# A change to a kernel

A Trainium2 kernel in Tile for eight cores. Each change is traced through the code before it is run; then its result is given, and at the end why.

## The inputs

From the reference program:

~~~python
kernel_name = 'mk_seq_preln_d1_jaxref_r8_8239ca'
~~~

The reference program's inputs, by name, type and shape, before any split over the cores:

~~~text
L0_attn_x: bfloat16 [4, 1024, 128]
L0_attn_wq: bfloat16 [1, 128, 128]
L0_attn_wk: bfloat16 [1, 128, 128]
L0_attn_wv: bfloat16 [1, 128, 128]
L0_attn_wo: bfloat16 [1, 128, 128]
L0_ffn_gate_weight: bfloat16 [8, 128]
L0_ffn_W1: bfloat16 [8, 128, 512]
L0_ffn_b1: bfloat16 [8, 512]
L0_ffn_W2: bfloat16 [8, 512, 128]
L0_ffn_b2: bfloat16 [8, 128]
L0_ffn_Ws1: bfloat16 [128, 512]
L0_ffn_bs1: bfloat16 [512]
L0_ffn_Ws2: bfloat16 [512, 128]
L0_ffn_bs2: bfloat16 [128]
~~~

## The kernel

This version passes the check below.

~~~python
import numpy as np
import ml_dtypes
import concourse.bass as bass
import concourse.tile as tile
from concourse import mybir
from concourse.libnrt import PhysicalAddress, logical_to_physical_core_id
from concourse.replica_groups import get_dma_mask_from_physical
BF = mybir.dt.bfloat16
F32 = mybir.dt.float32
ALU = mybir.AluOpType
ACTF = mybir.ActivationFunctionType
AX = mybir.AxisListType
T, D, F, E = 1024, 128, 512, 8
NT = 4
TOPK = 8192.0
ROUNDS = 7
NEG = -1.0e30
def input_shard_spec():
    return {"L0_attn_x": (("core_a", "core_b"), None, None)}
def _consts():
    half = D // 2
    pos = np.arange(T, dtype=np.float32)[:, None]
    fr = np.power(np.float32(10000.0), -np.arange(half, dtype=np.float32) / half)[None, :]
    rad = (pos * fr).astype(np.float32)
    c = np.cos(rad).T
    s = np.sin(rad).T
    cos = np.concatenate([c, c], 0)
    sin = np.concatenate([s, s], 0)
    trig = np.concatenate([cos, sin], 1)
    per_h = []
    for h in range(2):
        own = np.concatenate([np.arange(j * 256 + h * 128, j * 256 + h * 128 + 128) for j in range(NT)])
        q = np.arange(128)[:, None]
        k = np.arange(256)[None, :]
        m = np.where(k <= q + 128 * h, 0.0, NEG)
        mt = np.concatenate([m[:, b * 128:(b + 1) * 128].T for b in range(2)], 1)
        per_h.append(np.concatenate([cos[:, own], sin[:, own], m, mt], 1))
    bf = ml_dtypes.bfloat16
    return np.eye(128).astype(bf), trig.astype(bf), np.stack(per_h).astype(bf)
def kernel(tc: tile.TileContext, ins: dict, outs: list) -> None:
    nc = tc.nc
    out = outs[0]
    x = ins["L0_attn_x"]
    eye_np, trig_np, perh_np = _consts()
    eye_d = nc.inline_tensor(eye_np, name="c_eye")
    trig_d = nc.inline_tensor(trig_np, name="c_trig")
    perh_d = nc.inline_tensor(perh_np, name="c_perh")
    from contextlib import ExitStack
    with ExitStack() as st:
        P = st.enter_context(tc.sbuf_pool(name="sb", bufs=1))
        PA = st.enter_context(tc.psum_pool(name="psA", bufs=3))
        PB = st.enter_context(tc.psum_pool(name="psB", bufs=2))
        def sb(shape, dt, name):
            return P.tile(shape, dt, name=name)
        def psA(dt=F32):
            n = 1024 if dt == F32 else 2048
            return PA.tile([128, n], dt, name="pa", tag="pa")
        def psB(dt=F32):
            n = 512 if dt == F32 else 1024
            return PB.tile([128, n], dt, name="pb", tag="pb")
        xk = sb([128, 8, D], BF, "xk")
        xv = x[0, :, :].rearrange("(t p) d -> p t d", p=128)
        nc.sync.dma_start(out=xk[:, 0:4, :], in_=xv[:, 0:4, :])
        nc.scalar.dma_start(out=xk[:, 4:8, :], in_=xv[:, 4:8, :])
        eye = sb([128, 128], BF, "eye")
        nc.gpsimd.dma_start(out=eye[:], in_=eye_d[:, :])
        w4 = sb([128, 4, D], BF, "w4")
        nc.sync.dma_start(out=w4[:, 0, :], in_=ins["L0_attn_wq"][0, :, :])
        nc.scalar.dma_start(out=w4[:, 1, :], in_=ins["L0_attn_wk"][0, :, :])
        nc.gpsimd.dma_start(out=w4[:, 2, :], in_=ins["L0_attn_wv"][0, :, :])
        nc.gpsimd.dma_start(out=w4[:, 3, :], in_=ins["L0_attn_wo"][0, :, :])
        trig = sb([128, 2, T], BF, "trig")
        nc.sync.dma_start(out=trig[:], in_=trig_d[:, :].rearrange("p (a t) -> p a t", a=2))
        perh = sb([128, 1536], BF, "perh")
        sp_pid = nc.sync.partition_id()
        h_sp = sp_pid % 2
        nc.sync.dma_start(out=perh[:], in_=perh_d[bass.ds(h_sp, 1), :, :].rearrange("o p f -> p (o f)"))
        xown = sb([128, NT, D], BF, "xown")
        xov = x[0, :, :].rearrange("(j hh p) d -> hh p j d", hh=2, p=128)
        nc.sync.dma_start(out=xown[:], in_=xov[bass.ds(h_sp, 1), :, :, :].rearrange("o p j d -> p (o j) d"))
        rows = sb([128, 128], BF, "rows")
        nc.gpsimd.memset(rows[:], 0.0)
        nc.gpsimd.dma_start(out=rows[0:32, :], in_=ins["L0_ffn_b1"][:, :].rearrange("e (c p) -> (e c) p", p=128))
        nc.gpsimd.dma_start(out=rows[32:36, :], in_=ins["L0_ffn_bs1"][:].rearrange("(c p) -> c p", p=128))
        nc.gpsimd.dma_start(out=rows[64:72, :], in_=ins["L0_ffn_gate_weight"][:, :])
        b2s = sb([8, D], BF, "b2s")
        nc.gpsimd.dma_start(out=b2s[:], in_=ins["L0_ffn_b2"][:, :])
        bs2s = sb([1, D], BF, "bs2s")
        nc.gpsimd.dma_start(out=bs2s[:], in_=ins["L0_ffn_bs2"][:].unsqueeze(0))
        W1 = sb([128, 9, F], BF, "W1")
        W2 = sb([128, 9, 4, D], BF, "W2")
        nc.sync.dma_start(out=W1[:, 8, :], in_=ins["L0_ffn_Ws1"][:, :])
        nc.sync.dma_start(out=W2[:, 8, :, :], in_=ins["L0_ffn_Ws2"][:, :].rearrange("(c p) d -> p c d", p=128))
        for a in range(0, 8, 4):
            nc.sync.dma_start(out=W1[:, a:a + 4, :], in_=ins["L0_ffn_W1"][a:a + 4, :, :].rearrange("e d f -> d e f"))
            nc.sync.dma_start(out=W2[:, a:a + 4, :, :].rearrange("p e c d -> p (e c) d"),
                              in_=ins["L0_ffn_W2"][a:a + 4, :, :].rearrange("e (c p) d -> p (e c) d", p=128))
        epst = sb([128, 1], F32, "epst")
        nc.vector.memset(epst[:], 1e-5)
        mhalf = sb([128, 4], F32, "mhalf")
        nc.vector.memset(mhalf[:], -0.5)
        phalf = sb([128, 1], F32, "phalf")
        nc.vector.memset(phalf[:], 0.5)
        ones = sb([128, 128], BF, "ones")
        nc.vector.memset(ones[:], 1.0)
        onesf = sb([128, 128], F32, "onesf")
        nc.gpsimd.memset(onesf[:], 1.0)
        ident32 = sb([128, 128], F32, "ident32")
        nc.gpsimd.tensor_copy(ident32[:], eye[:])
        recv = sb([128, 8, NT * D], BF, "recv")
        nc.gpsimd.memset(recv[:], 0.0)
        S = sb([128, 256], F32, "S")
        osb = sb([128, NT, D], BF, "osb")
        wqr = sb([128, 2, D], BF, "wqr")
        for i in range(2):
            nc.vector.tensor_scalar(wqr[:, i, 0:64], w4[:, i, 64:128], -1.0, None, ALU.mult)
            nc.vector.tensor_copy(wqr[:, i, 64:128], w4[:, i, 0:64])
        pt = psB(BF)
        nc.tensor.transpose(pt[:, 0:128], w4[:, 2, :], eye[:])
        wvT = sb([128, 128], BF, "wvT")
        nc.scalar.copy(wvT[:], pt[:, 0:128])
        pvo = psB()
        nc.tensor.matmul(pvo[:, 0:128], wvT[:], w4[:, 3, :], start=True, stop=True)
        wvo = sb([128, 128], BF, "wvo")
        nc.scalar.copy(wvo[:], pvo[:, 0:128])
        st1 = sb([128, 8, 6], F32, "st1")
        mv1 = sb([128, 8, 2], F32, "mv1")
        ln1 = sb([128, 8], F32, "ln1")
        rs1 = sb([128, 8], F32, "rs1")
        xn = sb([128, 8, D], BF, "xn")
        xnT = sb([128, T], BF, "xnT")
        kT = sb([128, T], BF, "kT")
        qT = sb([128, NT, 128], BF, "qT")
        V = sb([128, 8, 132], BF, "V")
        nc.gpsimd.memset(V[:], 1.0)
        h_pe = nc.tensor.partition_id() % 2
        tA = sb([128, 1024], BF, "tA")
        tB = sb([128, 1024], BF, "tB")
        tAq = sb([128, 512], BF, "tAq")
        tBq = sb([128, 512], BF, "tBq")
        for c in range(2):
            sl = slice(4 * c, 4 * c + 4)
            for t in range(4 * c, 4 * c + 4):
                nc.vector.bn_stats(st1[:, t, :], xk[:, t, :])
                nc.vector.bn_aggr(mv1[:, t, :], st1[:, t, :])
            nc.scalar.activation(ln1[:, sl], mv1[:, sl, 1], ACTF.Ln, bias=epst[:])
            nc.scalar.activation(rs1[:, sl], ln1[:, sl], ACTF.Exp, scale=-0.5)
            ptx = psB(BF)
            for t in range(4 * c, 4 * c + 4):
                nc.vector.tensor_scalar(xn[:, t, :], xk[:, t, :], mv1[:, t, 0:1], rs1[:, t:t + 1], ALU.subtract, ALU.mult)
                nc.tensor.transpose(ptx[:, (t % 4) * 128:(t % 4 + 1) * 128], xn[:, t, :], eye[:])
            cs = slice(c * 512, c * 512 + 512)
            nc.scalar.copy(xnT[:, cs], ptx[:, 0:512])
            pk = psA()
            nc.tensor.matmul(pk[:, 0:512], w4[:, 1, :], xnT[:, cs], start=True, stop=True)
            nc.tensor.matmul(pk[:, 512:1024], wqr[:, 1, :], xnT[:, cs], start=True, stop=True)
            nc.vector.tensor_tensor(tA[:, cs], pk[:, 0:512], trig[:, 0, cs], ALU.mult)
            nc.vector.tensor_tensor(tB[:, cs], pk[:, 512:1024], trig[:, 1, cs], ALU.mult)
            nc.vector.tensor_tensor(kT[:, cs], tA[:, cs], tB[:, cs], ALU.add)
            own = xnT[:, cs].rearrange("p (j hh q) -> p hh j q", hh=2, q=128)[:, bass.ds(h_pe, 1), :, :]
            own = own.rearrange("p o j q -> p (o j) q")
            pq = psA()
            nc.tensor.matmul(pq[:, 0:256].rearrange("p (j q) -> p j q", q=128), w4[:, 0, :], own, start=True, stop=True)
            nc.tensor.matmul(pq[:, 512:768].rearrange("p (j q) -> p j q", q=128), wqr[:, 0, :], own, start=True, stop=True)
            qs = slice(c * 256, c * 256 + 256)
            nc.vector.tensor_tensor(tAq[:, qs], pq[:, 0:256], perh[:, c * 256:c * 256 + 256], ALU.mult)
            nc.vector.tensor_tensor(tBq[:, qs], pq[:, 512:768], perh[:, 512 + c * 256:512 + c * 256 + 256], ALU.mult)
            nc.vector.tensor_tensor(qT[:, 2 * c:2 * c + 2, :].rearrange("p j q -> p (j q)"), tAq[:, qs], tBq[:, qs], ALU.add)
            pvv = psB()
            for b in range(4):
                nc.tensor.matmul(pvv[:, b * 128:(b + 1) * 128], xnT[:, (4 * c + b) * 128:(4 * c + b + 1) * 128], wvo[:], start=True, stop=True)
            nc.scalar.copy(V[:, 4 * c:4 * c + 4, 0:128], pvv[:].rearrange("p (b m) -> p b m", m=128))
        prow = psB(BF)
        nc.tensor.transpose(prow[:, 0:128], rows[:], eye[:])
        b1T = sb([128, 36], F32, "b1T")
        nc.scalar.copy(b1T[:], prow[:, 0:36])
        gwT = sb([128, 8], BF, "gwT")
        nc.scalar.copy(gwT[:], prow[:, 64:72])
        nmax = sb([128, NT], F32, "nmax")
        dg = sb([128, NT, 128], BF, "dg")
        x2 = sb([128, NT, D], F32, "x2")
        rc = sb([128, NT], F32, "rc")
        st2 = sb([128, NT, 6], F32, "st2")
        mv2 = sb([128, NT, 2], F32, "mv2")
        ve2 = sb([128, NT], F32, "ve2")
        rs2 = sb([128, NT], F32, "rs2")
        xn2 = sb([128, NT, D], BF, "xn2")
        PT = sb([128, NT, 1024], BF, "PT")
        xn2T = sb([128, NT * 128], BF, "xn2T")
        for j in range(NT):
            n = 256 * (j + 1)
            s_ps = psA()
            for k0 in range(0, n, 512):
                k1 = min(n, k0 + 512)
                last = k1 == n
                nc.tensor.matmul(s_ps[:, k0:k1], qT[:, j, :], kT[:, k0:k1], start=True, stop=not last)
            nc.tensor.matmul(s_ps[:, n - 256:n], eye[:], perh[:, 1024:1280], start=False, stop=True)
            nc.vector.tensor_reduce(nmax[:, j:j + 1], s_ps[:, 0:n], AX.X, ALU.max, negate=True)
            nc.vector.tensor_scalar(dg[:, j, :], eye[:], nmax[:, j:j + 1], None, ALU.mult)
            nb = 2 * (j + 1)
            t_ps = psA()
            for kb in range(nb):
                o = t_ps[:, kb * 128:(kb + 1) * 128]
                nc.tensor.matmul(o, kT[:, kb * 128:(kb + 1) * 128], qT[:, j, :], start=True, stop=False)
                if kb >= nb - 2:
                    i = kb - (nb - 2)
                    nc.tensor.matmul(o, eye[:], perh[:, 1280 + i * 128:1280 + (i + 1) * 128], start=False, stop=False)
                nc.tensor.matmul(o, ones[:], dg[:, j, :], start=False, stop=True)
            nc.scalar.activation(PT[:, j, 0:n], t_ps[:, 0:n], ACTF.Exp, scale=1.0 / 128.0)
            pv = psB()
            for kb in range(nb):
                nc.tensor.matmul(pv[:, 0:129], PT[:, j, kb * 128:(kb + 1) * 128], V[:, kb, 0:129], start=(kb == 0), stop=(kb == nb - 1))
            nc.vector.reciprocal(rc[:, j:j + 1], pv[:, 128:129])
            nc.vector.scalar_tensor_tensor(x2[:, j, :], pv[:, 0:128], rc[:, j:j + 1], xown[:, j, :], ALU.mult, ALU.add)
            nc.vector.bn_stats(st2[:, j, :], x2[:, j, :])
            nc.vector.bn_aggr(mv2[:, j, :], st2[:, j, :])
            nc.vector.tensor_scalar(ve2[:, j:j + 1], mv2[:, j, 1:2], 1e-5, None, ALU.add)
            nc.gpsimd.tensor_tensor(rs2[:, j:j + 1], ve2[:, j:j + 1], mhalf[:, 0:1], ALU.pow)
            nc.vector.tensor_scalar(xn2[:, j, :], x2[:, j, :], mv2[:, j, 0:1], rs2[:, j:j + 1], ALU.subtract, ALU.mult)
            ptn = psB(BF)
            nc.tensor.transpose(ptn[:, 0:128], xn2[:, j, :], eye[:])
            nc.vector.tensor_copy(xn2T[:, j * 128:(j + 1) * 128], ptn[:, 0:128])
        lg = psB()
        for j in range(NT):
            nc.tensor.matmul(lg[:, j * 8:(j + 1) * 8], xn2T[:, j * 128:(j + 1) * 128], gwT[:], start=True, stop=True)
        lgv = lg[:, 0:32].rearrange("p (j e) -> p j e", e=8)
        mx = sb([128, NT], F32, "mx")
        z = sb([128, NT, 8], F32, "z")
        th = sb([128, NT * 8], F32, "th")
        num = sb([128, NT * 8], F32, "num")
        ex = sb([128, NT, 8], F32, "ex")
        sm = sb([128, NT], F32, "sm")
        sc = sb([128, NT, 8], F32, "sc")
        nc.vector.tensor_reduce(mx[:], lgv, AX.X, ALU.max)
        nc.vector.tensor_tensor(z[:], lgv, mx[:].unsqueeze(2).to_broadcast([128, NT, 8]), ALU.subtract)
        nc.scalar.activation(th[:], z[:].rearrange("p j e -> p (j e)"), ACTF.Tanh, scale=0.5)
        nc.vector.tensor_scalar(num[:], th[:], -1.0, 1.0, ALU.mult, ALU.add)
        nc.vector.reciprocal(num[:], num[:])
        nc.vector.scalar_tensor_tensor(ex[:].rearrange("p j e -> p (j e)"), th[:], 1.0, num[:], ALU.add, ALU.mult)
        nc.vector.tensor_reduce(sm[:], ex[:], AX.X, ALU.add)
        nc.vector.reciprocal(sm[:], sm[:])
        nc.vector.tensor_tensor(sc[:], ex[:], sm[:].unsqueeze(2).to_broadcast([128, NT, 8]), ALU.mult)
        scf = sc[:].rearrange("p j e -> p (j e)")
        pst = psB()
        for i in range(2):
            nc.tensor.transpose(pst[0:16, i * 128:(i + 1) * 128], scf[:, i * 16:(i + 1) * 16], ident32[:])
        sS = sb([16, 256], F32, "sS")
        nc.vector.tensor_copy(sS[:], pst[0:16, 0:256])
        with tc.collective(replica_groups=[list(range(8))], shared_outs=[S[:], recv[:]], sems=2) as cc:
            ssem, osem = cc.sems
            inc = cc.remote_dma_broadcast_einops(S[:], sS[:], remote_sem=ssem, repeat="R p c -> S (R p) c")
            cc.wait_inc(ssem, inc, acquire=[S[:]])
            lo = sb([128, 1], F32, "lo")
            w0 = sb([128, 1], F32, "w0")
            offs = sb([128, ROUNDS, 3], F32, "offs")
            stp = sb([128, ROUNDS], F32, "stp")
            scr = sb([128, 256], F32, "scr")
            ssq = sb([128, 1], F32, "ssq")
            nc.vector.scalar_tensor_tensor(scr[:], S[:], 1.0, S[:], ALU.mult, ALU.mult, accum_out=ssq[:])
            pss = psB()
            nc.tensor.matmul(pss[:, 0:1], onesf[:], ssq[:], start=True, stop=True)
            var = sb([128, 1], F32, "var")
            nc.vector.tensor_scalar(var[:], pss[:, 0:1], 1.0 / 32768.0, -1.0 / 64.0, ALU.mult, ALU.add)
            nc.vector.tensor_scalar(var[:], var[:], 1e-14, None, ALU.max)
            sig = sb([128, 1], F32, "sig")
            nc.gpsimd.tensor_tensor(sig[:], var[:], phalf[:], ALU.pow)
            nc.vector.tensor_scalar(lo[:], sig[:], -0.59, 0.125, ALU.mult, ALU.add)
            nc.vector.tensor_scalar(w0[:], sig[:], 2.36, None, ALU.mult)
            for r in range(ROUNDS):
                nc.vector.tensor_scalar(stp[:, r:r + 1], w0[:], 0.25 ** (r + 1), None, ALU.mult)
                for i in range(3):
                    nc.vector.tensor_scalar(offs[:, r, i:i + 1], w0[:], (i + 1) * 0.25 ** (r + 1), None, ALU.mult)
            for r in range(ROUNDS):
                thr = sb([128, 3], F32, f"thr{r}")
                cnt = sb([128, 3], F32, f"cnt{r}")
                cb = sb([128, 3], BF, f"cb{r}")
                nge = sb([128, 1], F32, f"nge{r}")
                ge3 = sb([128, 3], F32, f"ge3{r}")
                nlo = sb([128, 1], F32, f"lo{r}")
                nc.vector.tensor_scalar(thr[:], offs[:, r, :], lo[:], None, ALU.add)
                for i in range(3):
                    nc.vector.tensor_scalar(scr[:], S[:], thr[:, i:i + 1], None, ALU.is_ge, ALU.add, accum_out=cnt[:, i:i + 1])
                nc.vector.tensor_copy(cb[:], cnt[:])
                pc = psB()
                nc.tensor.matmul(pc[:, 0:3], ones[:], cb[:], start=True, stop=True)
                nc.vector.tensor_scalar(ge3[:], pc[:, 0:3], TOPK, None, ALU.is_ge, ALU.add, accum_out=nge[:])
                nc.vector.scalar_tensor_tensor(nlo[:], nge[:], stp[:, r:r + 1], lo[:], ALU.mult, ALU.add)
                lo = nlo
            g = sb([128, NT, 8], F32, "g")
            gf = g[:].rearrange("p j e -> p (j e)")
            nc.vector.scalar_tensor_tensor(gf, scf, lo[:], scf, ALU.is_ge, ALU.mult)
            pgt = psB()
            for j in range(NT):
                nc.tensor.transpose(pgt[0:8, j * 128:(j + 1) * 128], g[:, j, :], ident32[:])
            gT = sb([8, NT * 128], BF, "gT")
            nc.vector.tensor_copy(gT[:], pgt[0:8, 0:512])
            acc = sb([128, NT, D], F32, "acc")
            hts = [sb([128, 4, 512], BF, f"h{i}") for i in range(9)]
            ysb = sb([128, 8, NT * D], BF, "ysb")
            for e in [8] + list(range(8)):
                for cp in range(2):
                    pm = psA()
                    for i in range(2):
                        c = 2 * cp + i
                        nc.tensor.matmul(pm[:, i * 512:(i + 1) * 512], W1[:, e, c * 128:(c + 1) * 128], xn2T[:], start=True, stop=True)
                        nc.scalar.activation(hts[e][:, c, :], pm[:, i * 512:(i + 1) * 512], ACTF.Gelu_apprx_tanh, bias=b1T[:, e * 4 + c:e * 4 + c + 1])
                y = psB()
                for j in range(NT):
                    for c in range(4):
                        nc.tensor.matmul(y[:, j * 128:(j + 1) * 128], hts[e][:, c, j * 128:(j + 1) * 128], W2[:, e, c, :], start=(c == 0), stop=(c == 3 and e != 8))
                    if e == 8:
                        nc.tensor.matmul(y[:, j * 128:(j + 1) * 128], ones[0:1, 0:128], bs2s[:], start=False, stop=True)
                if e == 8:
                    nc.vector.tensor_tensor(acc[:].rearrange("p j d -> p (j d)"), x2[:].rearrange("p j d -> p (j d)"), y[:], ALU.add)
                else:
                    nc.vector.tensor_copy(ysb[:, e, :], y[:])
            pb2 = psB()
            for j in range(NT):
                nc.tensor.matmul(pb2[:, j * 128:(j + 1) * 128], gT[:, j * 128:(j + 1) * 128], b2s[:], start=True, stop=True)
            nc.vector.tensor_tensor(acc[:].rearrange("p j d -> p (j d)"), acc[:].rearrange("p j d -> p (j d)"), pb2[:], ALU.add)
            for e in range(8):
                for j in range(NT):
                    dst = osb if e == 7 else acc
                    nc.vector.scalar_tensor_tensor(dst[:, j, :], ysb[:, e, j * 128:(j + 1) * 128], g[:, j, e:e + 1], acc[:, j, :], ALU.mult, ALU.add)
            ofl = osb[:].rearrange("p j d -> p (j d)")
            for arm in tc.SwitchCoreId([mybir.EngineType.Pool], n=128):
                lg_id = arm.logical
                rank = lg_id % 8
                tgt = logical_to_physical_core_id(lg_id - rank, 0, trn_type="TRN2")
                me = arm.pa.phys
                if rank != 0:
                    mask = get_dma_mask_from_physical(me, tgt)
                    pa = PhysicalAddress.from_phys(tgt)
                    cc.remote_dma(recv[:, rank, :], ofl, remote_sem=osem, pid=pa.pnc, routing_id=pa.rid, dma_engine_mask=mask)
                else:
                    n = 0
                    for r in range(1, 8):
                        src = logical_to_physical_core_id(lg_id + r, 0, trn_type="TRN2")
                        n += bin(get_dma_mask_from_physical(src, tgt)).count("1")
                    cc.wait_inc(osem, n, acquire=[recv[:]])
            ov = out[:, :, :].rearrange("b (j hh p) d -> p b hh j d", hh=2, p=128)
            nc.sync.dma_start(out=ov[:, 0, 0, :, :], in_=osb[:])
            for r in range(1, 8):
                eng = nc.sync if r % 2 else nc.scalar
                eng.dma_start(out=ov[:, r // 2, r % 2, :, :], in_=recv[:, r, :].rearrange("p (j d) -> p j d", d=D))
~~~

## The check

Each version is built for the chip and then run in the instruction-level simulator with its race detector on. The run must end, and the outputs must be finite and agree with the reference within bounds. A version can fail by a data race, a semaphore race, a deadlock, NaN or inf, wrong values, a read of memory that it has not written, or a refusal by the build. The simulator fills memory that was never written with NaN and refuses most reads of bytes that still belong to an earlier tile. Tile gives a tile its slot at its first write; tiles of one tag take their slots in the order in which the code first writes them, while other ready work may be reordered; a deadlock over slots is found when the kernel is built.

## Change 1, to the kernel above

~~~diff
--- before.py
+++ after.py
@@ -2,7 +2,7 @@
 import ml_dtypes
 import concourse.bass as bass
 import concourse.tile as tile
-from concourse import mybir
+from concourse import bass_isa, mybir
 from concourse.libnrt import PhysicalAddress, logical_to_physical_core_id
 from concourse.replica_groups import get_dma_mask_from_physical
 BF = mybir.dt.bfloat16
@@ -10,11 +10,13 @@
 ALU = mybir.AluOpType
 ACTF = mybir.ActivationFunctionType
 AX = mybir.AxisListType
+RADD = bass_isa.ReduceOp.add
 T, D, F, E = 1024, 128, 512, 8
 NT = 4
 TOPK = 8192.0
-ROUNDS = 7
 NEG = -1.0e30
+FIRST = (-0.7, 0.3, 0.65, 1.0, 2.1)
+MIDS = 2
 def input_shard_spec():
     return {"L0_attn_x": (("core_a", "core_b"), None, None)}
 def _consts():
@@ -22,21 +24,17 @@
     pos = np.arange(T, dtype=np.float32)[:, None]
     fr = np.power(np.float32(10000.0), -np.arange(half, dtype=np.float32) / half)[None, :]
     rad = (pos * fr).astype(np.float32)
-    c = np.cos(rad).T
-    s = np.sin(rad).T
-    cos = np.concatenate([c, c], 0)
-    sin = np.concatenate([s, s], 0)
-    trig = np.concatenate([cos, sin], 1)
+    order = np.arange(T).reshape(4, 128, 2).transpose(0, 2, 1).reshape(-1)
+    c = np.cos(rad).T[:, order]
+    s = np.sin(rad).T[:, order]
+    trig = np.concatenate([c, c, s, s], 0).reshape(2, 128, T).transpose(1, 0, 2)
     per_h = []
+    p = np.arange(128)
     for h in range(2):
-        own = np.concatenate([np.arange(j * 256 + h * 128, j * 256 + h * 128 + 128) for j in range(NT)])
-        q = np.arange(128)[:, None]
-        k = np.arange(256)[None, :]
-        m = np.where(k <= q + 128 * h, 0.0, NEG)
-        mt = np.concatenate([m[:, b * 128:(b + 1) * 128].T for b in range(2)], 1)
-        per_h.append(np.concatenate([cos[:, own], sin[:, own], m, mt], 1))
+        m = [np.where(2 * p[None, :] + b <= 2 * p[:, None] + h, 0.0, NEG) for b in range(2)]
+        per_h.append(np.concatenate([m[0], m[1], m[0].T, m[1].T], 1))
     bf = ml_dtypes.bfloat16
-    return np.eye(128).astype(bf), trig.astype(bf), np.stack(per_h).astype(bf)
+    return np.eye(128).astype(bf), np.ascontiguousarray(trig).astype(bf), np.stack(per_h).astype(bf)
 def kernel(tc: tile.TileContext, ins: dict, outs: list) -> None:
     nc = tc.nc
     out = outs[0]
@@ -48,45 +46,43 @@
     from contextlib import ExitStack
     with ExitStack() as st:
         P = st.enter_context(tc.sbuf_pool(name="sb", bufs=1))
-        PA = st.enter_context(tc.psum_pool(name="psA", bufs=3))
-        PB = st.enter_context(tc.psum_pool(name="psB", bufs=2))
+        PA = st.enter_context(tc.psum_pool(name="psA", bufs=2))
+        PB = st.enter_context(tc.psum_pool(name="psB", bufs=3))
+        PC = st.enter_context(tc.psum_pool(name="psC", bufs=1))
         def sb(shape, dt, name):
             return P.tile(shape, dt, name=name)
         def psA(dt=F32):
-            n = 1024 if dt == F32 else 2048
-            return PA.tile([128, n], dt, name="pa", tag="pa")
+            return PA.tile([128, 1024 if dt == F32 else 2048], dt, name="pa", tag="pa")
         def psB(dt=F32):
-            n = 512 if dt == F32 else 1024
-            return PB.tile([128, n], dt, name="pb", tag="pb")
+            return PB.tile([128, 512 if dt == F32 else 1024], dt, name="pb", tag="pb")
+        def psC(dt=F32):
+            return PC.tile([128, 512 if dt == F32 else 1024], dt, name="pc", tag="pc")
+        nc.scalar.preload_act_table_set("natural_log_exp_and_others")
         xk = sb([128, 8, D], BF, "xk")
-        xv = x[0, :, :].rearrange("(t p) d -> p t d", p=128)
-        nc.sync.dma_start(out=xk[:, 0:4, :], in_=xv[:, 0:4, :])
-        nc.scalar.dma_start(out=xk[:, 4:8, :], in_=xv[:, 4:8, :])
+        xv = x[0, :, :].rearrange("(j p b) d -> p j (b d)", p=128, b=2)
+        nc.sync.dma_start(out=xk[:, 0:4, :].rearrange("p (j b) d -> p j (b d)", b=2), in_=xv[:, 0:2, :])
+        nc.scalar.dma_start(out=xk[:, 4:8, :].rearrange("p (j b) d -> p j (b d)", b=2), in_=xv[:, 2:4, :])
         eye = sb([128, 128], BF, "eye")
         nc.gpsimd.dma_start(out=eye[:], in_=eye_d[:, :])
         w4 = sb([128, 4, D], BF, "w4")
-        nc.sync.dma_start(out=w4[:, 0, :], in_=ins["L0_attn_wq"][0, :, :])
-        nc.scalar.dma_start(out=w4[:, 1, :], in_=ins["L0_attn_wk"][0, :, :])
+        nc.sync.dma_start(out=w4[:, 1, :], in_=ins["L0_attn_wk"][0, :, :])
+        nc.scalar.dma_start(out=w4[:, 0, :], in_=ins["L0_attn_wq"][0, :, :])
         nc.gpsimd.dma_start(out=w4[:, 2, :], in_=ins["L0_attn_wv"][0, :, :])
         nc.gpsimd.dma_start(out=w4[:, 3, :], in_=ins["L0_attn_wo"][0, :, :])
         trig = sb([128, 2, T], BF, "trig")
-        nc.sync.dma_start(out=trig[:], in_=trig_d[:, :].rearrange("p (a t) -> p a t", a=2))
-        perh = sb([128, 1536], BF, "perh")
-        sp_pid = nc.sync.partition_id()
-        h_sp = sp_pid % 2
+        nc.sync.dma_start(out=trig[:], in_=trig_d[:, :, :])
+        perh = sb([128, 512], BF, "perh")
+        h_sp = nc.sync.partition_id() % 2
         nc.sync.dma_start(out=perh[:], in_=perh_d[bass.ds(h_sp, 1), :, :].rearrange("o p f -> p (o f)"))
-        xown = sb([128, NT, D], BF, "xown")
-        xov = x[0, :, :].rearrange("(j hh p) d -> hh p j d", hh=2, p=128)
-        nc.sync.dma_start(out=xown[:], in_=xov[bass.ds(h_sp, 1), :, :, :].rearrange("o p j d -> p (o j) d"))
         rows = sb([128, 128], BF, "rows")
         nc.gpsimd.memset(rows[:], 0.0)
+        nc.gpsimd.dma_start(out=rows[64:72, :], in_=ins["L0_ffn_gate_weight"][:, :])
         nc.gpsimd.dma_start(out=rows[0:32, :], in_=ins["L0_ffn_b1"][:, :].rearrange("e (c p) -> (e c) p", p=128))
         nc.gpsimd.dma_start(out=rows[32:36, :], in_=ins["L0_ffn_bs1"][:].rearrange("(c p) -> c p", p=128))
-        nc.gpsimd.dma_start(out=rows[64:72, :], in_=ins["L0_ffn_gate_weight"][:, :])
-        b2s = sb([8, D], BF, "b2s")
-        nc.gpsimd.dma_start(out=b2s[:], in_=ins["L0_ffn_b2"][:, :])
         bs2s = sb([1, D], BF, "bs2s")
         nc.gpsimd.dma_start(out=bs2s[:], in_=ins["L0_ffn_bs2"][:].unsqueeze(0))
+        b2bc = sb([128, 8, D], BF, "b2bc")
+        nc.sync.dma_start(out=b2bc[:], in_=ins["L0_ffn_b2"][:, :].unsqueeze(0).to_broadcast([128, 8, D]))
         W1 = sb([128, 9, F], BF, "W1")
         W2 = sb([128, 9, 4, D], BF, "W2")
         nc.sync.dma_start(out=W1[:, 8, :], in_=ins["L0_ffn_Ws1"][:, :])
@@ -95,22 +91,32 @@
             nc.sync.dma_start(out=W1[:, a:a + 4, :], in_=ins["L0_ffn_W1"][a:a + 4, :, :].rearrange("e d f -> d e f"))
             nc.sync.dma_start(out=W2[:, a:a + 4, :, :].rearrange("p e c d -> p (e c) d"),
                               in_=ins["L0_ffn_W2"][a:a + 4, :, :].rearrange("e (c p) d -> p (e c) d", p=128))
+        zz = sb([128, 512], BF, "zz")
+        nc.vector.memset(zz[:], 0.0)
         epst = sb([128, 1], F32, "epst")
         nc.vector.memset(epst[:], 1e-5)
-        mhalf = sb([128, 4], F32, "mhalf")
-        nc.vector.memset(mhalf[:], -0.5)
-        phalf = sb([128, 1], F32, "phalf")
-        nc.vector.memset(phalf[:], 0.5)
         ones = sb([128, 128], BF, "ones")
         nc.vector.memset(ones[:], 1.0)
-        onesf = sb([128, 128], F32, "onesf")
-        nc.gpsimd.memset(onesf[:], 1.0)
         ident32 = sb([128, 128], F32, "ident32")
         nc.gpsimd.tensor_copy(ident32[:], eye[:])
-        recv = sb([128, 8, NT * D], BF, "recv")
+        V = sb([128, 8, 132], BF, "V")
+        nc.vector.memset(V[:, :, 128:129], 1.0)
+        frac = sb([128, MIDS + 1, 5], F32, "frac")
+        for r in range(MIDS):
+            for i in range(3):
+                nc.vector.memset(frac[:, r, i:i + 1], (i + 1) * 0.25 ** (r + 1))
+            nc.vector.memset(frac[:, r, 3:4], 0.25 ** (r + 1))
+        for i in range(5):
+            nc.vector.memset(frac[:, MIDS, i:i + 1], i * 0.25 ** (MIDS + 1))
+        arw = sb([128, 8], F32, "arw")
+        nc.vector.memset(arw[:], 1.0)
+        nc.gpsimd.partition_all_reduce(arw[:], arw[:], 128, RADD)
+        recv = sb([128, 8, NT, D], BF, "recv")
         nc.gpsimd.memset(recv[:], 0.0)
         S = sb([128, 256], F32, "S")
-        osb = sb([128, NT, D], BF, "osb")
+        pw = psC()
+        for i in range(9):
+            nc.tensor.matmul(pw[:], zz[:, 0:128], zz[:], start=True, stop=True)
         wqr = sb([128, 2, D], BF, "wqr")
         for i in range(2):
             nc.vector.tensor_scalar(wqr[:, i, 0:64], w4[:, i, 64:128], -1.0, None, ALU.mult)
@@ -127,17 +133,20 @@
         mv1 = sb([128, 8, 2], F32, "mv1")
         ln1 = sb([128, 8], F32, "ln1")
         rs1 = sb([128, 8], F32, "rs1")
+        nb1 = sb([128, 8], F32, "nb1")
         xn = sb([128, 8, D], BF, "xn")
         xnT = sb([128, T], BF, "xnT")
         kT = sb([128, T], BF, "kT")
         qT = sb([128, NT, 128], BF, "qT")
-        V = sb([128, 8, 132], BF, "V")
-        nc.gpsimd.memset(V[:], 1.0)
         h_pe = nc.tensor.partition_id() % 2
+        h_dv = nc.vector.partition_id() % 2
+        kr = sb([128, 1024], BF, "kr")
         tA = sb([128, 1024], BF, "tA")
         tB = sb([128, 1024], BF, "tB")
         tAq = sb([128, 512], BF, "tAq")
         tBq = sb([128, 512], BF, "tBq")
+        xown = sb([128, NT, D], BF, "xown")
+        nc.vector.tensor_copy(xown[:], xk[:].rearrange("p (j b) d -> p b j d", b=2)[:, bass.ds(h_dv, 1), :, :].rearrange("p o j d -> p (o j) d"))
         for c in range(2):
             sl = slice(4 * c, 4 * c + 4)
             for t in range(4 * c, 4 * c + 4):
@@ -145,26 +154,33 @@
                 nc.vector.bn_aggr(mv1[:, t, :], st1[:, t, :])
             nc.scalar.activation(ln1[:, sl], mv1[:, sl, 1], ACTF.Ln, bias=epst[:])
             nc.scalar.activation(rs1[:, sl], ln1[:, sl], ACTF.Exp, scale=-0.5)
+            nc.vector.scalar_tensor_tensor(nb1[:, sl], mv1[:, sl, 0], -1.0, rs1[:, sl], ALU.mult, ALU.mult)
             ptx = psB(BF)
             for t in range(4 * c, 4 * c + 4):
-                nc.vector.tensor_scalar(xn[:, t, :], xk[:, t, :], mv1[:, t, 0:1], rs1[:, t:t + 1], ALU.subtract, ALU.mult)
+                if t % 2:
+                    nc.scalar.activation(xn[:, t, :], xk[:, t, :], ACTF.Identity, bias=nb1[:, t:t + 1], scale=rs1[:, t:t + 1])
+                else:
+                    nc.vector.tensor_scalar(xn[:, t, :], xk[:, t, :], mv1[:, t, 0:1], rs1[:, t:t + 1], ALU.subtract, ALU.mult)
                 nc.tensor.transpose(ptx[:, (t % 4) * 128:(t % 4 + 1) * 128], xn[:, t, :], eye[:])
             cs = slice(c * 512, c * 512 + 512)
             nc.scalar.copy(xnT[:, cs], ptx[:, 0:512])
             pk = psA()
+            nc.tensor.matmul(pk[:, 512:1024], wqr[:, 1, :], xnT[:, cs], start=True, stop=True)
             nc.tensor.matmul(pk[:, 0:512], w4[:, 1, :], xnT[:, cs], start=True, stop=True)
-            nc.tensor.matmul(pk[:, 512:1024], wqr[:, 1, :], xnT[:, cs], start=True, stop=True)
+            nc.scalar.copy(kr[:, cs], pk[:, 512:1024])
             nc.vector.tensor_tensor(tA[:, cs], pk[:, 0:512], trig[:, 0, cs], ALU.mult)
-            nc.vector.tensor_tensor(tB[:, cs], pk[:, 512:1024], trig[:, 1, cs], ALU.mult)
+            nc.vector.tensor_tensor(tB[:, cs], kr[:, cs], trig[:, 1, cs], ALU.mult)
             nc.vector.tensor_tensor(kT[:, cs], tA[:, cs], tB[:, cs], ALU.add)
-            own = xnT[:, cs].rearrange("p (j hh q) -> p hh j q", hh=2, q=128)[:, bass.ds(h_pe, 1), :, :]
-            own = own.rearrange("p o j q -> p (o j) q")
+            def own(ap, hreg):
+                v = ap.rearrange("p (j hh q) -> p hh j q", hh=2, q=128)[:, bass.ds(hreg, 1), :, :]
+                return v.rearrange("p o j q -> p (o j) q")
+            v3 = lambda ap: ap.rearrange("p (j q) -> p j q", q=128)
             pq = psA()
-            nc.tensor.matmul(pq[:, 0:256].rearrange("p (j q) -> p j q", q=128), w4[:, 0, :], own, start=True, stop=True)
-            nc.tensor.matmul(pq[:, 512:768].rearrange("p (j q) -> p j q", q=128), wqr[:, 0, :], own, start=True, stop=True)
+            nc.tensor.matmul(v3(pq[:, 0:256]), w4[:, 0, :], own(xnT[:, cs], h_pe), start=True, stop=True)
+            nc.tensor.matmul(v3(pq[:, 512:768]), wqr[:, 0, :], own(xnT[:, cs], h_pe), start=True, stop=True)
             qs = slice(c * 256, c * 256 + 256)
-            nc.vector.tensor_tensor(tAq[:, qs], pq[:, 0:256], perh[:, c * 256:c * 256 + 256], ALU.mult)
-            nc.vector.tensor_tensor(tBq[:, qs], pq[:, 512:768], perh[:, 512 + c * 256:512 + c * 256 + 256], ALU.mult)
+            nc.vector.tensor_tensor(v3(tAq[:, qs]), v3(pq[:, 0:256]), own(trig[:, 0, cs], h_dv), ALU.mult)
+            nc.vector.tensor_tensor(v3(tBq[:, qs]), v3(pq[:, 512:768]), own(trig[:, 1, cs], h_dv), ALU.mult)
             nc.vector.tensor_tensor(qT[:, 2 * c:2 * c + 2, :].rearrange("p j q -> p (j q)"), tAq[:, qs], tBq[:, qs], ALU.add)
             pvv = psB()
             for b in range(4):
@@ -187,14 +203,19 @@
         xn2 = sb([128, NT, D], BF, "xn2")
         PT = sb([128, NT, 1024], BF, "PT")
         xn2T = sb([128, NT * 128], BF, "xn2T")
+        mx = sb([128, NT], F32, "mx")
+        th = sb([128, NT, 8], F32, "th")
+        num = sb([128, NT, 8], F32, "num")
+        ex = sb([128, NT, 8], F32, "ex")
+        sm = sb([128, NT], F32, "sm")
+        sc = sb([128, NT, 8], F32, "sc")
         for j in range(NT):
             n = 256 * (j + 1)
             s_ps = psA()
             for k0 in range(0, n, 512):
                 k1 = min(n, k0 + 512)
-                last = k1 == n
-                nc.tensor.matmul(s_ps[:, k0:k1], qT[:, j, :], kT[:, k0:k1], start=True, stop=not last)
-            nc.tensor.matmul(s_ps[:, n - 256:n], eye[:], perh[:, 1024:1280], start=False, stop=True)
+                nc.tensor.matmul(s_ps[:, k0:k1], qT[:, j, :], kT[:, k0:k1], start=True, stop=k1 != n)
+            nc.tensor.matmul(s_ps[:, n - 256:n], eye[:], perh[:, 0:256], start=False, stop=True)
             nc.vector.tensor_reduce(nmax[:, j:j + 1], s_ps[:, 0:n], AX.X, ALU.max, negate=True)
             nc.vector.tensor_scalar(dg[:, j, :], eye[:], nmax[:, j:j + 1], None, ALU.mult)
             nb = 2 * (j + 1)
@@ -204,44 +225,40 @@
                 nc.tensor.matmul(o, kT[:, kb * 128:(kb + 1) * 128], qT[:, j, :], start=True, stop=False)
                 if kb >= nb - 2:
                     i = kb - (nb - 2)
-                    nc.tensor.matmul(o, eye[:], perh[:, 1280 + i * 128:1280 + (i + 1) * 128], start=False, stop=False)
+                    nc.tensor.matmul(o, eye[:], perh[:, 256 + i * 128:256 + (i + 1) * 128], start=False, stop=False)
                 nc.tensor.matmul(o, ones[:], dg[:, j, :], start=False, stop=True)
             nc.scalar.activation(PT[:, j, 0:n], t_ps[:, 0:n], ACTF.Exp, scale=1.0 / 128.0)
             pv = psB()
             for kb in range(nb):
                 nc.tensor.matmul(pv[:, 0:129], PT[:, j, kb * 128:(kb + 1) * 128], V[:, kb, 0:129], start=(kb == 0), stop=(kb == nb - 1))
-            nc.vector.reciprocal(rc[:, j:j + 1], pv[:, 128:129])
-            nc.vector.scalar_tensor_tensor(x2[:, j, :], pv[:, 0:128], rc[:, j:j + 1], xown[:, j, :], ALU.mult, ALU.add)
+            js = slice(j, j + 1)
+            nc.vector.reciprocal(rc[:, js], pv[:, 128:129])
+            nc.vector.scalar_tensor_tensor(x2[:, j, :], pv[:, 0:128], rc[:, js], xown[:, j, :], ALU.mult, ALU.add)
             nc.vector.bn_stats(st2[:, j, :], x2[:, j, :])
             nc.vector.bn_aggr(mv2[:, j, :], st2[:, j, :])
-            nc.vector.tensor_scalar(ve2[:, j:j + 1], mv2[:, j, 1:2], 1e-5, None, ALU.add)
-            nc.gpsimd.tensor_tensor(rs2[:, j:j + 1], ve2[:, j:j + 1], mhalf[:, 0:1], ALU.pow)
-            nc.vector.tensor_scalar(xn2[:, j, :], x2[:, j, :], mv2[:, j, 0:1], rs2[:, j:j + 1], ALU.subtract, ALU.mult)
+            nc.scalar.activation(ve2[:, js], mv2[:, j, 1:2], ACTF.Ln, bias=epst[:])
+            nc.scalar.activation(rs2[:, js], ve2[:, js], ACTF.Exp, scale=-0.5)
+            nc.vector.tensor_scalar(xn2[:, j, :], x2[:, j, :], mv2[:, j, 0:1], rs2[:, js], ALU.subtract, ALU.mult)
             ptn = psB(BF)
             nc.tensor.transpose(ptn[:, 0:128], xn2[:, j, :], eye[:])
             nc.vector.tensor_copy(xn2T[:, j * 128:(j + 1) * 128], ptn[:, 0:128])
-        lg = psB()
-        for j in range(NT):
-            nc.tensor.matmul(lg[:, j * 8:(j + 1) * 8], xn2T[:, j * 128:(j + 1) * 128], gwT[:], start=True, stop=True)
-        lgv = lg[:, 0:32].rearrange("p (j e) -> p j e", e=8)
-        mx = sb([128, NT], F32, "mx")
-        z = sb([128, NT, 8], F32, "z")
-        th = sb([128, NT * 8], F32, "th")
-        num = sb([128, NT * 8], F32, "num")
-        ex = sb([128, NT, 8], F32, "ex")
-        sm = sb([128, NT], F32, "sm")
-        sc = sb([128, NT, 8], F32, "sc")
-        nc.vector.tensor_reduce(mx[:], lgv, AX.X, ALU.max)
-        nc.vector.tensor_tensor(z[:], lgv, mx[:].unsqueeze(2).to_broadcast([128, NT, 8]), ALU.subtract)
-        nc.scalar.activation(th[:], z[:].rearrange("p j e -> p (j e)"), ACTF.Tanh, scale=0.5)
-        nc.vector.tensor_scalar(num[:], th[:], -1.0, 1.0, ALU.mult, ALU.add)
-        nc.vector.reciprocal(num[:], num[:])
-        nc.vector.scalar_tensor_tensor(ex[:].rearrange("p j e -> p (j e)"), th[:], 1.0, num[:], ALU.add, ALU.mult)
-        nc.vector.tensor_reduce(sm[:], ex[:], AX.X, ALU.add)
-        nc.vector.reciprocal(sm[:], sm[:])
-        nc.vector.tensor_tensor(sc[:], ex[:], sm[:].unsqueeze(2).to_broadcast([128, NT, 8]), ALU.mult)
+            lg = psB()
+            nc.tensor.matmul(lg[:, 0:8], xn2T[:, j * 128:(j + 1) * 128], gwT[:], start=True, stop=True)
+            nc.vector.tensor_reduce(mx[:, js], lg[:, 0:8], AX.X, ALU.max)
+            nc.vector.tensor_scalar(ex[:, j, :], lg[:, 0:8], mx[:, js], None, ALU.subtract)
+            if j < NT - 1:
+                nc.scalar.activation(th[:, j, :], ex[:, j, :], ACTF.Exp, accum_out=sm[:, js])
+                nc.vector.reciprocal(sm[:, js], sm[:, js])
+                nc.vector.tensor_scalar(sc[:, j, :], th[:, j, :], sm[:, js], None, ALU.mult)
+            else:
+                nc.scalar.activation(th[:, j, :], ex[:, j, :], ACTF.Tanh, scale=0.5)
+                nc.vector.tensor_scalar(num[:, j, :], th[:, j, :], -1.0, 1.0, ALU.mult, ALU.add)
+                nc.vector.reciprocal(num[:, j, :], num[:, j, :])
+                nc.vector.scalar_tensor_tensor(ex[:, j, :], th[:, j, :], 1.0, num[:, j, :], ALU.add, ALU.mult, accum_out=sm[:, js])
+                nc.vector.reciprocal(sm[:, js], sm[:, js])
+                nc.vector.tensor_scalar(sc[:, j, :], ex[:, j, :], sm[:, js], None, ALU.mult)
         scf = sc[:].rearrange("p j e -> p (j e)")
-        pst = psB()
+        pst = psC()
         for i in range(2):
             nc.tensor.transpose(pst[0:16, i * 128:(i + 1) * 128], scf[:, i * 16:(i + 1) * 16], ident32[:])
         sS = sb([16, 256], F32, "sS")
@@ -250,53 +267,70 @@
             ssem, osem = cc.sems
             inc = cc.remote_dma_broadcast_einops(S[:], sS[:], remote_sem=ssem, repeat="R p c -> S (R p) c")
             cc.wait_inc(ssem, inc, acquire=[S[:]])
+            scr = sb([128, 256], F32, "scr")
+            mad = sb([128, 1], F32, "mad")
+            madt = sb([128, 1], F32, "madt")
+            thr = sb([128, 7], F32, "thr")
+            nc.vector.memset(thr[:, 0:1], 0.0)
+            nc.vector.memset(thr[:, 6:7], 0.5)
+            nc.vector.tensor_scalar(scr[:, 0:32], scf, 0.125, None, ALU.max, ALU.add, accum_out=mad[:])
+            nc.gpsimd.partition_all_reduce(madt[:], mad[:], 128, RADD)
+            nc.vector.tensor_scalar(madt[:], madt[:], 2.0 / 4096.0, -0.25, ALU.mult, ALU.add)
+            nc.vector.tensor_scalar(madt[:], madt[:], 1e-7, None, ALU.max)
+            for i, a in enumerate(FIRST):
+                nc.vector.tensor_scalar(thr[:, i + 1:i + 2], madt[:], a, 0.125, ALU.mult, ALU.add)
+            def count(thr_ap, n, tag):
+                cnt = sb([128, n], F32, f"cnt{tag}")
+                tot = sb([128, n], F32, f"tot{tag}")
+                for i in range(n):
+                    nc.vector.tensor_scalar(scr[:], S[:], thr_ap[:, i:i + 1], None, ALU.is_ge, ALU.add, accum_out=cnt[:, i:i + 1])
+                nc.gpsimd.partition_all_reduce(tot[:], cnt[:], 128, RADD)
+                return tot
+            tot = count(thr[:, 1:6], 5, "a")
+            ge = sb([128, 5], F32, "ge")
             lo = sb([128, 1], F32, "lo")
-            w0 = sb([128, 1], F32, "w0")
-            offs = sb([128, ROUNDS, 3], F32, "offs")
-            stp = sb([128, ROUNDS], F32, "stp")
-            scr = sb([128, 256], F32, "scr")
-            ssq = sb([128, 1], F32, "ssq")
-            nc.vector.scalar_tensor_tensor(scr[:], S[:], 1.0, S[:], ALU.mult, ALU.mult, accum_out=ssq[:])
-            pss = psB()
-            nc.tensor.matmul(pss[:, 0:1], onesf[:], ssq[:], start=True, stop=True)
-            var = sb([128, 1], F32, "var")
-            nc.vector.tensor_scalar(var[:], pss[:, 0:1], 1.0 / 32768.0, -1.0 / 64.0, ALU.mult, ALU.add)
-            nc.vector.tensor_scalar(var[:], var[:], 1e-14, None, ALU.max)
-            sig = sb([128, 1], F32, "sig")
-            nc.gpsimd.tensor_tensor(sig[:], var[:], phalf[:], ALU.pow)
-            nc.vector.tensor_scalar(lo[:], sig[:], -0.59, 0.125, ALU.mult, ALU.add)
-            nc.vector.tensor_scalar(w0[:], sig[:], 2.36, None, ALU.mult)
-            for r in range(ROUNDS):
-                nc.vector.tensor_scalar(stp[:, r:r + 1], w0[:], 0.25 ** (r + 1), None, ALU.mult)
-                for i in range(3):
-                    nc.vector.tensor_scalar(offs[:, r, i:i + 1], w0[:], (i + 1) * 0.25 ** (r + 1), None, ALU.mult)
-            for r in range(ROUNDS):
-                thr = sb([128, 3], F32, f"thr{r}")
-                cnt = sb([128, 3], F32, f"cnt{r}")
-                cb = sb([128, 3], BF, f"cb{r}")
+            hi = sb([128, 1], F32, "hi")
+            w = sb([128, 1], F32, "w")
+            tmp = sb([128, 5], F32, "tmp")
+            tmp2 = sb([128, 5], F32, "tmp2")
+            nc.vector.scalar_tensor_tensor(tmp[:], tot[:], TOPK, thr[:, 1:6], ALU.is_ge, ALU.mult)
+            nc.vector.tensor_reduce(lo[:], tmp[:], AX.X, ALU.max)
+            nc.vector.tensor_scalar(lo[:], lo[:], 0.0, None, ALU.max)
+            nc.vector.scalar_tensor_tensor(tmp2[:], tot[:], TOPK, thr[:, 1:6], ALU.is_ge, ALU.add)
+            nc.vector.tensor_reduce(hi[:], tmp2[:], AX.X, ALU.min)
+            nc.vector.tensor_scalar(hi[:], hi[:], 0.5, None, ALU.min)
+            nc.vector.tensor_tensor(w[:], hi[:], lo[:], ALU.subtract)
+            offs = sb([128, MIDS + 1, 5], F32, "offs")
+            nc.vector.tensor_scalar(offs[:].rearrange("p a b -> p (a b)"), frac[:].rearrange("p a b -> p (a b)"), w[:], None, ALU.mult)
+            for r in range(MIDS):
+                tr = sb([128, 3], F32, f"tr{r}")
                 nge = sb([128, 1], F32, f"nge{r}")
                 ge3 = sb([128, 3], F32, f"ge3{r}")
-                nlo = sb([128, 1], F32, f"lo{r}")
-                nc.vector.tensor_scalar(thr[:], offs[:, r, :], lo[:], None, ALU.add)
-                for i in range(3):
-                    nc.vector.tensor_scalar(scr[:], S[:], thr[:, i:i + 1], None, ALU.is_ge, ALU.add, accum_out=cnt[:, i:i + 1])
-                nc.vector.tensor_copy(cb[:], cnt[:])
-                pc = psB()
-                nc.tensor.matmul(pc[:, 0:3], ones[:], cb[:], start=True, stop=True)
-                nc.vector.tensor_scalar(ge3[:], pc[:, 0:3], TOPK, None, ALU.is_ge, ALU.add, accum_out=nge[:])
-                nc.vector.scalar_tensor_tensor(nlo[:], nge[:], stp[:, r:r + 1], lo[:], ALU.mult, ALU.add)
+                nlo = sb([128, 1], F32, f"nlo{r}")
+                nc.vector.tensor_scalar(tr[:], offs[:, r, 0:3], lo[:], None, ALU.add)
+                tot = count(tr, 3, f"m{r}")
+                nc.vector.tensor_scalar(ge3[:], tot[:], TOPK, None, ALU.is_ge, ALU.add, accum_out=nge[:])
+                nc.vector.scalar_tensor_tensor(nlo[:], nge[:], offs[:, r, 3:4], lo[:], ALU.mult, ALU.add)
                 lo = nlo
-            g = sb([128, NT, 8], F32, "g")
-            gf = g[:].rearrange("p j e -> p (j e)")
-            nc.vector.scalar_tensor_tensor(gf, scf, lo[:], scf, ALU.is_ge, ALU.mult)
-            pgt = psB()
-            for j in range(NT):
-                nc.tensor.transpose(pgt[0:8, j * 128:(j + 1) * 128], g[:, j, :], ident32[:])
-            gT = sb([8, NT * 128], BF, "gT")
-            nc.vector.tensor_copy(gT[:], pgt[0:8, 0:512])
+            tr = sb([128, 5], F32, "trl")
+            nc.vector.tensor_scalar(tr[:], offs[:, MIDS, :], lo[:], None, ALU.add)
+            tot = count(tr, 5, "l")
+            den = sb([128, 4], F32, "den")
+            fr = sb([128, 4], F32, "fr")
+            fsum = sb([128, 1], F32, "fsum")
+            tau = sb([128, 1], F32, "tau")
+            nc.vector.tensor_tensor(den[:], tot[:, 0:4], tot[:, 1:5], ALU.subtract)
+            nc.vector.tensor_scalar(den[:], den[:], 1e-3, None, ALU.max)
+            nc.vector.reciprocal(den[:], den[:])
+            nc.vector.scalar_tensor_tensor(fr[:], tot[:, 0:4], -TOPK, den[:], ALU.add, ALU.mult)
+            nc.vector.tensor_scalar(fr[:], fr[:], 0.0, 1.0, ALU.max, ALU.min)
+            nc.vector.tensor_reduce(fsum[:], fr[:], AX.X, ALU.add)
+            nc.vector.scalar_tensor_tensor(tau[:], fsum[:], offs[:, MIDS, 1:2], lo[:], ALU.mult, ALU.add)
+            g = sb([128, NT, 8], BF, "g")
+            nc.vector.scalar_tensor_tensor(g[:].rearrange("p j e -> p (j e)"), scf, tau[:], scf, ALU.is_ge, ALU.mult)
             acc = sb([128, NT, D], F32, "acc")
             hts = [sb([128, 4, 512], BF, f"h{i}") for i in range(9)]
-            ysb = sb([128, 8, NT * D], BF, "ysb")
+            ysb = sb([128, NT, 8, D], BF, "ysb")
             for e in [8] + list(range(8)):
                 for cp in range(2):
                     pm = psA()
@@ -310,36 +344,34 @@
                         nc.tensor.matmul(y[:, j * 128:(j + 1) * 128], hts[e][:, c, j * 128:(j + 1) * 128], W2[:, e, c, :], start=(c == 0), stop=(c == 3 and e != 8))
                     if e == 8:
                         nc.tensor.matmul(y[:, j * 128:(j + 1) * 128], ones[0:1, 0:128], bs2s[:], start=False, stop=True)
+                y3 = y[:].rearrange("p (j d) -> p j d", d=D)
                 if e == 8:
-                    nc.vector.tensor_tensor(acc[:].rearrange("p j d -> p (j d)"), x2[:].rearrange("p j d -> p (j d)"), y[:], ALU.add)
+                    nc.vector.tensor_tensor(acc[:], x2[:], y3, ALU.add)
                 else:
-                    nc.vector.tensor_copy(ysb[:, e, :], y[:])
-            pb2 = psB()
-            for j in range(NT):
-                nc.tensor.matmul(pb2[:, j * 128:(j + 1) * 128], gT[:, j * 128:(j + 1) * 128], b2s[:], start=True, stop=True)
-            nc.vector.tensor_tensor(acc[:].rearrange("p j d -> p (j d)"), acc[:].rearrange("p j d -> p (j d)"), pb2[:], ALU.add)
-            for e in range(8):
-                for j in range(NT):
-                    dst = osb if e == 7 else acc
-                    nc.vector.scalar_tensor_tensor(dst[:, j, :], ysb[:, e, j * 128:(j + 1) * 128], g[:, j, e:e + 1], acc[:, j, :], ALU.mult, ALU.add)
-            ofl = osb[:].rearrange("p j d -> p (j d)")
+                    nc.vector.tensor_tensor(ysb[:, :, e, :], y3, b2bc[:, e:e + 1, :].to_broadcast([128, NT, D]), ALU.add)
+            yg = sb([128, NT, 8, D], BF, "yg")
+            for hf in range(2):
+                pf = psB()
+                for j in range(2 * hf, 2 * hf + 2):
+                    nc.vector.tensor_tensor(yg[:, j, :, :], ysb[:, j, :, :], g[:, j, :].unsqueeze(2).to_broadcast([128, 8, D]), ALU.mult)
+                    for e in range(8):
+                        nc.tensor.matmul(pf[:, (j % 2) * 128:(j % 2 + 1) * 128], eye[:], yg[:, j, e, :], start=(e == 0), stop=(e == 7))
+                    nc.vector.tensor_tensor(recv[:, 0, j, :], pf[:, (j % 2) * 128:(j % 2 + 1) * 128], acc[:, j, :], ALU.add)
             for arm in tc.SwitchCoreId([mybir.EngineType.Pool], n=128):
-                lg_id = arm.logical
-                rank = lg_id % 8
-                tgt = logical_to_physical_core_id(lg_id - rank, 0, trn_type="TRN2")
-                me = arm.pa.phys
+                rank = arm.logical % 8
+                tgt = logical_to_physical_core_id(arm.logical - rank, 0, trn_type="TRN2")
                 if rank != 0:
-                    mask = get_dma_mask_from_physical(me, tgt)
+                    mask = get_dma_mask_from_physical(arm.pa.phys, tgt)
                     pa = PhysicalAddress.from_phys(tgt)
-                    cc.remote_dma(recv[:, rank, :], ofl, remote_sem=osem, pid=pa.pnc, routing_id=pa.rid, dma_engine_mask=mask)
+                    cc.remote_dma(recv[:, rank, :, :].rearrange("p j d -> p (j d)"), recv[:, 0, :, :].rearrange("p j d -> p (j d)"), remote_sem=osem, pid=pa.pnc, routing_id=pa.rid, dma_engine_mask=mask)
                 else:
                     n = 0
                     for r in range(1, 8):
-                        src = logical_to_physical_core_id(lg_id + r, 0, trn_type="TRN2")
+                        src = logical_to_physical_core_id(arm.logical + r, 0, trn_type="TRN2")
                         n += bin(get_dma_mask_from_physical(src, tgt)).count("1")
                     cc.wait_inc(osem, n, acquire=[recv[:]])
-            ov = out[:, :, :].rearrange("b (j hh p) d -> p b hh j d", hh=2, p=128)
-            nc.sync.dma_start(out=ov[:, 0, 0, :, :], in_=osb[:])
-            for r in range(1, 8):
-                eng = nc.sync if r % 2 else nc.scalar
-                eng.dma_start(out=ov[:, r // 2, r % 2, :, :], in_=recv[:, r, :].rearrange("p (j d) -> p j d", d=D))
+            st8 = sb([128, 4, NT, 2, D], BF, "st8")
+            for b in range(4):
+                nc.vector.tensor_copy(st8[:, b, :, :, :].rearrange("p j h d -> p h j d"), recv[:, 2 * b:2 * b + 2, :, :])
+                eng = nc.sync if b % 2 == 0 else nc.scalar
+                eng.dma_start(out=out[b, :, :].rearrange("(j p hh) d -> p j (hh d)", hh=2, p=128), in_=st8[:, b, :, :, :].rearrange("p j h d -> p j (h d)"))
~~~

### Trace

1. Hunks in order.
- Header: `RADD`, `FIRST`, `MIDS = 2`; `ROUNDS` goes.
- `_consts`: tokens reordered to (j, b, p); `trig` becomes [128, 2, T]; `perh` shrinks to 512 columns of masks.
- Pools: psA has 2 buffers of 2 banks, psB 3 of 1, psC 1 of 1.
- Loads: `xk` pairs adjacent tokens; `b2bc` replaces `b2s`; the `xown` DMA goes.
- Constants: `zz`, `frac` [128, 3, 5], `arw` with an all-reduce, a narrower `V` memset, `recv` as 4-D, warm-up tile `pw`.
- LN1 and rope: `nb1`, an ACT path for odd t, `kr`, `xown` by vector copy, `own()` on `trig`.
- Attention loop: new mask offsets, Ln/Exp for `rs2`, gating moved inside the loop.
- Collective: `mad`, `thr`, `count`, a bracket, 2 middle rounds, a last round with interpolation, `g` in BF.
- Experts: `ysb` re-laid, `yg`, `pf` accumulation through `eye`, sum written into `recv[:, 0]`.
- Output: `recv[:, 0]` as remote source, `st8` staging, 4 stores.

2. Token order. `"(j p b) d -> p j (b d)"` puts token 256j+2p+b in `xk[p, 2j+b]`. `order` reshaped (4, 128, 2) and transposed (0, 2, 1) gives column (2j+b)*128+p the same token, so `trig` agrees. Concatenating c, c, s, s gives 256 rows, and the reshape and transpose give [128, 2, T], which the DMA copies. The mask `2*k+b <= 2*q+h` is causality inside pair block j. `perh[:, 0:256]` holds m0 and m1; `256 + i * 128` picks the transposes, the last slice ending at 512. The indices agree.

3. Is `xown` the right half? `"p (j b) d -> p b j d"` sliced at `h_dv` leaves [128, 1, 4, 128], merged to [128, 4, 128]. Queries use `own(xnT, h_pe)` and `own(trig, h_dv)`, both the parity of the partition id. For c=1, `cs` is 512:1024 and the result is two blocks of 128, matching `v3(tAq[:, qs])` of 256 columns. They match.

4. PSUM space: 2*2+3+1 = 8 banks, exactly the eight that the Trainium skill's PSUM page gives. `pw` takes the psC slot, is written nine times from the zeroed `zz`, and is never read; `pst` follows it, so release depends only on the matmuls. psA in a j trip goes `s_ps`, then `t_ps` after `dg`; two slots suffice. psB goes `pv`, `ptn`, `lg`, each drained before what follows needs it. No slot cycle appears.

5. Does `kr` collide with the read of `pk[:, 0:512]`? The ACT read covers the second bank of `pk`, the vector read the first. Separate banks do not collide.

6. `V` is no longer filled whole. `nc.vector.memset(V[:, :, 128:129], 1.0)` writes column 128 and the copy writes 0:128; the matmul reads `V[:, kb, 0:129]`. Columns 129 to 131 stay unwritten but unread.

7. Gating per j. For j = 0..2, Exp with `accum_out=sm[:, js]`, reciprocal, scale. For j = 3, (1+t)/(1-t) with t = tanh(z/2) equals e^z. `num[:, 0:3]` is never written, and `num[:, j, :]` is read only at j = 3. `sc` is complete before `scf` is transposed.

8. `frac`: who writes every column? With `MIDS = 2` its shape is [128, 3, 5].
- r=0: `for i in range(3)` writes columns 0, 1, 2 with 0.25, 0.5, 0.75; then `frac[:, r, 3:4]` gets 0.25. Column 4 is not written.
- r=1: columns 0, 1, 2 and 3. Column 4 is not written.
- Last: `for i in range(5): nc.vector.memset(frac[:, MIDS, i:i + 1], ...)` fills row 2 whole.

So 13 of 15 columns are written; flat columns 4 and 9 are not. No other line writes `frac`.

9. Is the gap ever read? `nc.vector.tensor_scalar(offs[:].rearrange("p a b -> p (a b)"), frac[:].rearrange("p a b -> p (a b)"), w[:], None, ALU.mult)` takes all 15 columns. Flat 4 and 9 are therefore read, on every core and every schedule. The pool has `bufs=1` and `frac` its own name, so no other tile supplies those bytes. They hold the simulator's NaN fill, and the product would leave NaN in `offs[:, 0, 4]` and `offs[:, 1, 4]` if the read were let through.

10. Does that NaN reach the output? Later reads are `offs[:, r, 0:3]`, `offs[:, r, 3:4]`, `offs[:, MIDS, :]` and `offs[:, MIDS, 1:2]`. None touches column 4 of rows 0 or 1. The values would come out finite; the fault is the read itself, which the check counts as a failure.

11. Threshold. `mad` sums max(s, 0.125) over 4096 local scores, so 2/4096 minus 0.25 is the mean deviation. The estimate is local, hence the cores have slightly different brackets, but the counts use the shared `S`. `thr` columns 1 to 5 are written before `count` and before `tmp`. `lo` is the largest threshold with count at least 8192, `hi` the smallest below it. Two quartering rounds and four final cells leave w/64 per cell; with w about 0.35 deviations and some 2900 scores in it, a cell holds about 45, and interpolation misses by a few. The old range of 2.36 sigma over 4^7 missed by about one or two. That is a small value risk.

12. Experts. `ysb` plus `b2bc` times the gate, summed through `eye`, equals the former sum with the bias gated. In `pf`, group j%2=0 ends at e=7 before group 1 starts, so the bit clearing by the second `start` harms no open partial sum. The vector read of the first half shares a bank with the second group's writes; Tile orders same-bank pairs.

13. `recv[:, 0]` is written locally, while remote cores write `recv[:, 1..7]` on rank 0; these are disjoint. The send reads slice 0 after the vector adds. `cc.wait_inc(osem, n, acquire=[recv[:]])` precedes the `st8` copies, and the increments are as before. The store pattern (j p hh) matches the token order.

14. Build legality: the all-reduces take SBUF fp32, and no GPSIMD operand lies in PSUM. The Trainium skill does not say how `partition_all_reduce` or `preload_act_table_set` is built.

15. Weighing: the read of `frac` columns 4 and 9 is certain and is met before any value comparison. The small threshold risk ranks below it. The run is expected to stop at the `offs` instruction as a read of unwritten memory; the nearest alternative is the same bytes being reported as NaN on the way.

Verdict before the run: it reads memory that it has not written, or goes out of bounds (chance of passing: 7 in 100).

### Result

The version read memory that it had not written, or went out of bounds.

~~~text
concourse.bass_interp.WorkerFailure: Worker process crashed during simulation: 1 (exit code 1), 2 (exit code 1), 3 (exit code 1), 4 (exit code 1), 5 (exit code 1), 6 (exit code 1), 7 (exit code 1), 8 (exit code 1)
Worker 1 raised RuntimeError: Attempt to read data for sbuf tensor frac_150 (id: 21) accessed memory that's partially uninitialized
(The other workers' errors are in this exception's `raised`, and on stderr.)
~~~

## Trying a fix

Steps 8 and 9 found this fault: the message's `frac_150`, "partially uninitialized", is the [128, 3, 5] tile whose flat columns 4 and 9 nothing writes before the `offs` instruction reads all 15. A repair can write both; widening the `frac[:, r, 3:4]` memset does so.

~~~diff
--- before.py
+++ after.py
@@ -106,5 +106,5 @@
             for i in range(3):
                 nc.vector.memset(frac[:, r, i:i + 1], (i + 1) * 0.25 ** (r + 1))
-            nc.vector.memset(frac[:, r, 3:4], 0.25 ** (r + 1))
+            nc.vector.memset(frac[:, r, 3:5], 0.25 ** (r + 1))
         for i in range(5):
             nc.vector.memset(frac[:, MIDS, i:i + 1], i * 0.25 ** (MIDS + 1))
~~~

With `3:5` the middle rows fill columns 0 to 4 and the last row was already whole, so 15 of 15 columns are written before the read. Column 4 of rows 0 and 1 is used by nothing later, so no value changes and no space is added. What remains is what the stopped run hid: the two middle rounds, the interpolated threshold, the bf16 gate and the send from `recv[:, 0]`. A selection off by a few scores is the main risk. Chance of passing: 82 in 100.

The patched version passed the check.

The run confirms that with the wider memset the check passes, including the interpolated threshold; the patched version was not run on a chip. The patch cures the fault by writing the bytes, adds no order and gives up no part of the change. The forecast's "used by nothing later" is too wide: the `offs` multiply reads column 4, and only its products there go unread. No other place needs mending.

## Why change 1 failed

The rule comes from the check and the message: a vector engine instruction's read of bytes never written fails, whether or not its result is used. Before the change, each round filled three columns of `offs` and one of `stp` from `w0`, with no table read flattened.

On a chip (not run) leftover bytes would be multiplied by `w` into two `offs` columns that nobody reads. The vector engine works element by element here, so the used columns keep their values; by the code only the checker objects.

The trace in hindsight. The verdict before the run was right, and steps 8 to 10 hold.

Step 11 is partly a guess: "w about 0.35 deviations and some 2900 scores in it" assumes one pair of `FIRST` thresholds and a shape of the scores that no line prints. The patched version keeps this interpolation and met the bounds, which settles the doubt for the check's inputs only. Step 14 left two builder calls open; the first run, which reached the simulator, already shows that the build accepted them.

To carry over. When a tile is filled slice by slice and then read in one instruction, count the written elements against all that the instruction reads, even where the extra results are never used.
